# A change to a kernel

A Trainium2 kernel in raw Bass. Each change is traced through the code before it is run; then its result is given, and at the end why.

## The inputs

From the reference program:

~~~python
kernel_name = 'mk_adj_preln_d2_adj_512_a20f2c'
_drawn_inputs = setup_inputs
def setup_inputs(seed: int = 0):
    np.random.seed(seed)
    _w = jnp.asarray
    def _rec_inputs():
        import jax
        import jax.numpy as jnp
        _gk = jax.random.key(seed)
        x = -0.0002928 + 1 * jax.random.normal(jax.random.fold_in(_gk, 1), (4096, 512), jnp.float32)
        _a = jax.random.bernoulli(jax.random.fold_in(_gk, 2), 0.00390625, (4096, 4096))
        _a = jnp.logical_or(_a, jnp.swapaxes(_a, -1, -2))
        _a = jnp.logical_or(_a, jnp.eye(4096, dtype=bool))
        _af = _a.astype(jnp.float32)
        _af = _af * jax.random.uniform(jax.random.fold_in(_gk, 3), (4096, 4096), jnp.float32, 0.05, 1)
        adj = _af
        return x, adj
    x, adj = _rec_inputs()
    def _L0_gnn_setup():
        import jax, jax.numpy as jnp
        import numpy as np
        N = 8192
        D = 512
        key = jax.random.key(seed)
        k_h, k_a, k_q, k_k, k_v = jax.random.split(key, 5)
        H = jax.random.normal(k_h, (N, D), dtype=jnp.float32)
        A = jax.random.uniform(k_a, (N, N), dtype=jnp.float32)
        W_Q = jax.random.uniform(k_q, (D, D), dtype=jnp.float32)
        W_K = jax.random.uniform(k_k, (D, D), dtype=jnp.float32)
        W_V = jax.random.uniform(k_v, (D, D), dtype=jnp.float32)
        return {'H': H, 'A': A, 'W_Q': W_Q, 'W_K': W_K, 'W_V': W_V}
    _L0_gnn_all = _L0_gnn_setup()
    _L0_gnn_in = {k: v for k, v in _L0_gnn_all.items() if k in ('W_Q', 'W_K', 'W_V', )}
    del _L0_gnn_all
    def _L1_gnn_setup():
        import jax, jax.numpy as jnp
        import numpy as np
        N, DIN, F, H = (4096, 512, 64, 8)
        EPS = float(np.finfo(np.float64).eps)
        key = jax.random.key(seed)
        ks = jax.random.split(key, 6)
        scale_k = (6.0 / (DIN + F)) ** 0.5
        scale_a = (6.0 / (F + 1)) ** 0.5
        return {'x': jax.random.normal(ks[0], (N, DIN), jnp.float32), 'adj': jax.random.normal(ks[1], (N, N), jnp.float32), 'kernels': jax.random.uniform(ks[2], (H, DIN, F), jnp.float32, -scale_k, scale_k), 'attn_self': jax.random.uniform(ks[3], (H, F), jnp.float32, -scale_a, scale_a), 'attn_neigh': jax.random.uniform(ks[4], (H, F), jnp.float32, -scale_a, scale_a), 'biases': jnp.zeros((H, F), jnp.float32)}
    _L1_gnn_all = _L1_gnn_setup()
    _L1_gnn_in = {k: v for k, v in _L1_gnn_all.items() if k in ('kernels', 'attn_self', 'attn_neigh', 'biases', )}
    del _L1_gnn_all
    return {
        "x": x,
        "adj": adj,
        "L0_gnn_W_Q": _L0_gnn_in["W_Q"],
        "L0_gnn_W_K": _L0_gnn_in["W_K"],
        "L0_gnn_W_V": _L0_gnn_in["W_V"],
        "L1_gnn_kernels": _L1_gnn_in["kernels"],
        "L1_gnn_attn_self": _L1_gnn_in["attn_self"],
        "L1_gnn_attn_neigh": _L1_gnn_in["attn_neigh"],
        "L1_gnn_biases": _L1_gnn_in["biases"],
    }
def setup_inputs(seed=0):
    import zlib
    import numpy as np
    out = dict(_drawn_inputs(seed))
    spreads = {'L1_gnn_biases': (0.0, 0.8)}
    factors = {'L0_gnn_W_Q': 8.0,
     'L0_gnn_W_K': 7.871,
     'L1_gnn_kernels': 8.0,
     'L1_gnn_attn_self': 8.0,
     'L1_gnn_attn_neigh': 8.0}
    for name, (base, spread) in spreads.items():
        noise = np.random.default_rng([zlib.crc32(name.encode()), seed]).standard_normal(out[name].shape)
        drawn = base * np.exp(spread * noise) if base else spread * noise
        out[name] = jnp.asarray(drawn.astype(out[name].dtype))
    for name, factor in factors.items():
        out[name] = (out[name] * factor).astype(out[name].dtype)
    return out
~~~

## The kernel

This version passes the check below. Parts that the changes do not touch are left out, as marked.

~~~python
from contextlib import ExitStack
import numpy as np
import concourse.bass as bass
from concourse import mybir
ALU = mybir.AluOpType
ACT = mybir.ActivationFunctionType
AX = mybir.AxisListType
F32 = mybir.dt.float32
F16 = mybir.dt.float16
P = 128
N, D = 4096, 512
HEADS, F = 8, 64
BLOCKS = N // P
DT = D // P
CHUNK = 512
CHUNKS = N // CHUNK
TPC = CHUNK // P
LN_EPS = 1e-5
SUM_EPS = float(np.finfo(np.float64).eps)
P_SCALE = 2.0 ** 15
G_TOP = 1024.0
LEAST = 1e-30
M_TOP = 1024.0
W_TOP = 64.0
GROUPS = 2
GH = HEADS // GROUPS
PIECE_ROWS = 32
ROWS_USED = 18
NEAR_ONES, FAR_ONES = (1, 4, 6, 10, 15), (0, 3, 5, 9, 14)
# ... lines 30 to 36 stand in the diff
        self.number = 2 * pair + offset
        self.parity = offset % 2
        self.pair = pair + offset // 2
def ge(eng, sem, value):
    if isinstance(value, int) and value <= 0:
        return
    eng.wait_ge(sem, value)
def hold(eng, held):
    eng.sem_inc(held, 1)
def pipeline(eng, step, lag):
    def static(j):
        step(lambda k: RowBlock(j // 2, j % 2 - k) if 0 <= j - k < BLOCKS else None)
    for j in range(4):
        static(j)
    with eng.Fori(2, BLOCKS // 2) as pair:
        for offset in range(2):
            step(lambda k: RowBlock(pair, offset - k))
    for j in range(BLOCKS, BLOCKS + lag):
        static(j)
def open_allocator(nc, stack, prefix):
    def sb(name, shape, dt=F32):
        return stack.enter_context(nc.sbuf_tensor(prefix + name, shape, dt))
    def ps(name, shape=(P, CHUNK)):
        return stack.enter_context(nc.psum_tensor(prefix + name, list(shape), F32))
    def sem(name):
        return stack.enter_context(nc.semaphore(prefix + name))
    return sb, ps, sem
def make_identity(nc, ident):
    with nc.semaphore("ident_zeroed") as zeroed, nc.semaphore("ident_done") as done, nc.Block() as block:
        @block.gpsimd
        def _(pool):
            pool.memset(ident[:, :], 0.0).then_inc(zeroed, 1)
            pool.wait_ge(zeroed, 1)
            pool.affine_select(out=ident[:, :], in_=ident[:, :], compare_op=ALU.not_equal, fill=1.0,
                               base=0, pattern=[[-1, P]], channel_multiplier=1).then_inc(done, 1)
            pool.wait_ge(done, 1)
def prepare_weights(nc, ident, wqT, wkT, wv, wvT, m_parts, v_parts, m_unit, v_unit):
    with ExitStack() as stack:
        sb, ps, sem = open_allocator(nc, stack, "m_")
        wq_sb = sb("wq", [P, DT, D])
        wk_sb = sb("wk", [P, DT, D])
        wvT_sb = sb("wvT", [P, DT, D])
        wv_sb = sb("wv", [P, DT, D])
        m_sb = sb("m", [P, DT, D])
        m_top = sb("m_top", [P, 1])
        m_diagonal = sb("m_diagonal", [P, P])
        m_inverse = sb("m_inverse", [P, 1])
        top = sb("top", [P, DT])
        unit = sb("unit", [P, DT])
        diagonal = sb("diagonal", [P, DT, P])
        ones = sb("ones", [P, P])
        scale = sb("scale", [P, D])
        psM, psW, psTop = [ps("psM0"), ps("psM1")], ps("psW"), ps("psTop")
        m_step, m_spread, parts_step = sem("m_step"), sem("m_spread"), sem("parts_step")
        loaded, product, copied = sem("loaded"), sem("product"), sem("copied")
# ... lines 92 to 106 left out
        def _(pe):
            pe.wait_ge(loaded, 32)
            for rows in range(DT):
                ge(pe, copied, rows - 1)
                for t in range(DT):
                    mm = pe.matmul(psM[rows % 2][:, :], wq_sb[:, t, rows * P:(rows + 1) * P], wk_sb[:, t, :],
                                   start=(t == 0), stop=(t == DT - 1))
                mm.then_inc(product, 1)
            pe.wait_ge(ones_ready, 1)
            pe.wait_ge(diagonal_ready, DT)
            for t in range(DT):
                mm = pe.matmul(psW[:, t * P:(t + 1) * P], ones[:, :], diagonal[:, t, :], start=True, stop=True)
            mm.then_inc(spread, 1)
# ... lines 120 to 122 left out
        def _(act):
            for rows in range(DT):
                act.wait_ge(product, rows + 1)
                act.activation(m_sb[:, rows, :], psM[rows % 2][:, :], ACT.Copy).then_inc(copied, 1)
# ... lines 127 to 171 left out
def project_rows(nc, ident, rows, weights, res):
    with ExitStack() as stack:
        sb, ps, sem = open_allocator(nc, stack, "q_")
# ... lines 175 to 210 left out
        x_rows = rows.rearrange("(b p) d -> b p d", p=P)
        @block.sync
        def _(sp):
            def step(at):
                b = at(0)
                ge(sp, h_ready, b.number - 1)
                sp.dma_start(xin[:, b.parity, :], x_rows[b.number]).then_inc(x_loaded[b.parity], 16)
            pipeline(sp, step, 0)
        @block.scalar
        def _(act):
            def step(at):
# ... lines 222 to 225 left out
                if a:
# ... lines 227 to 229 left out
                    act.activation(hT[:, a.parity, 0, :], psT[a.parity][:, :], ACT.Copy).then_inc(hT_high, 1)
                if z:
                    act.wait_ge(v_ready, z.number + 1)
                    hold(act, held_v)
                    act.activation(res["v_hi"][:, z.number, :], psV[z.parity][:, :], ACT.Copy).then_inc(v_high, 1)
                if b:
                    act.wait_ge(norm_ready, b.number + 1)
                    ge(act, hT_ready, b.number - 1)
                    act.activation(h[:, b.parity, :], xin[:, b.parity, :], ACT.Relu,
                                   bias=shift[:, b.parity:b.parity + 1],
                                   scale=rstd[:, b.parity:b.parity + 1]).then_inc(h_ready, 1)
                if z:
                    act.wait_ge(gT_ready, z.number + 1)
                    ge(act, stored[z.parity], 16 * z.pair)
                    act.activation(gT[:, z.parity, 0, :], psG[:, :], ACT.Copy).then_inc(gT_high, 1)
            pipeline(act, step, 2)
        @block.tensor
        def _(pe):
            def product(ps, row, parts, ready):
                passes = ((0, 0), (0, 1), (1, 0))
                for i, (h_part, w_part) in enumerate(passes):
# ... lines 251 to 254 left out
                    for t in range(DT):
                        mm = pe.matmul(ps[row.parity][:, :], hT[:, row.parity, h_part, t * P:(t + 1) * P],
                                       parts[:, w_part, t, :], start=(i == 0 and t == 0),
                                       stop=(i == len(passes) - 1 and t == DT - 1))
                mm.then_inc(ready, 1)
            def step(at):
                a, z = at(1), at(2)
                if a:
                    pe.wait_ge(h_ready, a.number + 1)
                    ge(pe, hT_low, a.number - 1)
                    for t in range(DT):
                        mm = pe.transpose(psT[a.parity][:, t * P:(t + 1) * P], h[:, a.parity, t * P:(t + 1) * P],
                                          ident[:, :])
                    mm.then_inc(hT_ready, 1)
                if z:
# ... lines 270 to 273 left out
                    for t in range(DT):
                        mm = pe.transpose(psG[:, t * P:(t + 1) * P], gs[:, t * P:(t + 1) * P], ident[:, :])
                    mm.then_inc(gT_ready, 1)
# ... lines 277 to 281 left out
        def _(pool):
            def step(at):
                a, z = at(1), at(2)
                if a:
                    for part, (ready, kept) in enumerate(((hT_high, "hT_hi"), (hT_low, "hT_lo"))):
                        pool.wait_ge(ready, a.number + 1)
                        pool.tensor_copy(res[kept][:, :, a.number, :],
                                         hT[:, a.parity, part, :].rearrange("p (t q) -> p t q", t=DT)
                                         ).then_inc(hT_kept, 1)
                if z:
# ... lines 292 to 294 left out
                    pool.dma_start(res["g_dram"][z.number], gT[:, z.parity, :, :]).then_inc(stored[z.parity], 16)
# ... lines 296 to 301 left out
        def _(dve):
            SMALL = 6
            def variance(b):
                n = b.number
                dve.wait_ge(x_loaded[b.parity], 16 * (b.pair + 1))
                dve.bn_stats(stats[:, :], xin[:, b.parity, :]).then_inc(dve_stat, 1)
# ... lines 308 to 311 left out
                dve.tensor_scalar(var[:, :], mv[:, 1:2], LN_EPS, None, ALU.add).then_inc(var_ready, 1)
            def norm(b):
# ... lines 314 to 320 left out
                dve.tensor_scalar(corr[:, :], vrr[:, :], -0.5, 1.5, ALU.mult, ALU.add).then_inc(dve_stat, 1)
                dve.wait_ge(dve_stat, SMALL * n + 5)
                dve.tensor_tensor(rstd[:, b.parity:b.parity + 1], r0[:, :], corr[:, :], ALU.mult).then_inc(dve_stat, 1)
                dve.wait_ge(dve_stat, SMALL * n + 6)
                dve.scalar_tensor_tensor(out=shift[:, b.parity:b.parity + 1], in0=mv[:, 0:1], scalar=-1.0,
                                         in1=rstd[:, b.parity:b.parity + 1],
                                         op0=ALU.mult, op1=ALU.mult).then_inc(norm_ready, 1)
            def scale_g(z):
# ... lines 329 to 331 left out
                dve.tensor_reduce(gtop[:, :], psY[z.parity][:, :], AX.X, ALU.max,
# ... lines 333 to 341 left out
                dve.tensor_scalar(gs[:, :], psY[z.parity][:, :], ginv[:, :], None, ALU.mult).then_inc(gs_ready, 1)
            def split_hT(a):
                dve.wait_ge(hT_high, a.number + 1)
                dve.tensor_tensor(hT[:, a.parity, 1, :], psT[a.parity][:, :], hT[:, a.parity, 0, :],
                                  ALU.subtract).then_inc(hT_low, 1)
            def split_v(z):
                dve.wait_ge(v_high, z.number + 1)
                dve.tensor_tensor(res["v_lo"][:, z.number, :], psV[z.parity][:, :], res["v_hi"][:, z.number, :],
                                  ALU.subtract).then_inc(v_low, 1)
            def split_g(z):
                dve.wait_ge(gT_high, z.number + 1)
                dve.tensor_tensor(gT[:, z.parity, 1, :], psG[:, :], gT[:, z.parity, 0, :],
# ... lines 354 to 368 left out
def attend(nc, ident, res):
# ... lines 370 to 374 left out
    with ExitStack() as stack:
        sb, ps, sem = open_allocator(nc, stack, "a_")
# ... lines 377 to 417 left out
        def _(sp):
            def step(at):
                b, a = at(0), at(1)
                if b:
                    ge(sp, scores_ready, CHUNKS * (b.number - 1))
                    sp.dma_start(gT[:, b.parity, :, :], res["g_dram"][b.number]).then_inc(g_loaded[b.parity], 16)
                    for q in range(CHUNKS // 2):
                        ge(sp, scores_taken, CHUNKS * (b.number - 1) + 2 * q + 2)
                        cols = slice(2 * q * CHUNK, (2 * q + 2) * CHUNK)
                        sp.dma_start(adj[:, cols], adj_rows[b.number, :, cols]).then_inc(adj_loaded[q], 16)
                if a:
                    for q in range(TURNS):
                        cols = slice(q * TURN, (q + 1) * TURN)
# ... lines 431 to 439 left out
        def _(pool):
# ... lines 441 to 445 left out
            def store_flags(b, q):
# ... lines 447 to 453 left out
                pool.dma_start(mask_rows[q * STRIP // MC:(q + 1) * STRIP // MC, :, b.number, :
                                         ].rearrange("c p m -> p c m"),
                               flags[:, q % 2, :].rearrange("p (c m) -> p c m", m=MC)).then_inc(flags_stored[q % 2], 16)
# ... lines 457 to 476 left out
        def _(pe):
            def score(b, c):
                if c == 0:
                    pe.wait_ge(g_loaded[b.parity], 16 * (b.pair + 1))
                ge(pe, scores_taken, CHUNKS * b.number + c - 1)
                parts = [(g, t, hT) for t in range(DT) for g, hT in ((1, "hT_hi"), (0, "hT_lo"), (0, "hT_hi"))]
                for i, (g, t, hT) in enumerate(parts):
                    mm = pe.matmul(psS[c % 2][:, :], gT[:, b.parity, g, t * P:(t + 1) * P],
                                   res[hT][:, t, c * TPC:(c + 1) * TPC, :],
                                   start=(i == 0), stop=(i == len(parts) - 1))
                mm.then_inc(scores_ready, 1)
            def weighted_mean(a):
                ge(pe, mean_ready, a.number - 1)
                for k in range(BLOCKS):
                    if k % (TURN // P) == 0:
                        pe.wait_ge(pT_loaded[k // (TURN // P)], 32 * (a.number + 1))
                    for i, (pT, v) in enumerate(((pT_lo, "v_hi"), (pT_hi, "v_lo"), (pT_hi, "v_hi"))):
                        mm = pe.matmul(psU[a.parity][:, :], pT[:, k * P:(k + 1) * P], res[v][:, k, :],
                                       start=(k == 0 and i == 0), stop=(k == BLOCKS - 1 and i == 2))
                    if k % (TURN // P) == TURN // P - 1:
                        mm.then_inc(pT_used, 1)
# ... lines 498 to 506 left out
        def _(act):
            def step(at):
                b = at(0)
                if b:
                    act.wait_ge(neg_ready, b.number + 1)
                    act.activation(scores[:, :], scores[:, :], ACT.Exp, bias=neg_max[:, b.parity:b.parity + 1],
                                   accum_out=sums[:, b.parity:b.parity + 1]).then_inc(exp_ready, 1)
                    act.wait_ge(exp_ready, b.number + 1)
                    for q in range(TURNS):
                        cols = slice(q * TURN, (q + 1) * TURN)
# ... lines 517 to 520 left out
        def _(dve):
            def step(at):
                b, a = at(0), at(1)
                if b:
                    ge(dve, scores_taken, CHUNKS * (b.number - 1))
                    dve.tensor_copy(row_scale[:, b.parity:b.parity + 1], res["row_scale"][:, bass.ds(b.number, 1)]
                                    ).then_inc(scale_ready, 1)
                    dve.wait_ge(scale_ready, b.number + 1)
                for c in range(CHUNKS):
                    cols = slice(c * CHUNK, (c + 1) * CHUNK)
                    if b:
# ... lines 532 to 538 left out
                        dve.tensor_tensor_reduce(out=scores[:, cols], in0=psS[c % 2][:, :], in1=adj[:, cols],
                                                 scale=row_scale[:, b.parity:b.parity + 1], scalar=-3.0e38,
                                                 op0=ALU.mult, op1=ALU.max, accum_out=maxes[:, c:c + 1]
                                                 ).then_inc(scores_taken, 1)
                if b:
                    dve.wait_ge(scores_taken, CHUNKS * (b.number + 1))
                    dve.tensor_reduce(neg_max[:, b.parity:b.parity + 1], maxes[:, :], AX.X, ALU.max,
                                      negate=True).then_inc(neg_ready, 1)
                    for q in range(TURNS):
                        cols = slice(q * TURN, (q + 1) * TURN)
# ... lines 549 to 552 left out
                if a:
                    dve.wait_ge(exp_ready, a.number + 1)
                    dve.reciprocal(recip[:, :], sums[:, a.parity:a.parity + 1]).then_inc(recip_ready, 1)
# ... lines 556 to 559 left out
                    dve.scalar_tensor_tensor(out=x1_out[:, :], in0=psU[a.parity][:, :], scalar=recip[:, :],
# ... lines 561 to 565 left out
                    dve.tensor_tensor(x1_out[:, :], x1_out[:, :], x_in[:, :], ALU.add).then_inc(x1_ready, 1)
# ... lines 567 to 576 left out
def graph_rows(nc, ident, st, terms, res):
    XS = 4
    with ExitStack() as stack:
        sb, ps, sem = open_allocator(nc, stack, "g_")
# ... lines 581 to 604 left out
        def _(sp):
            for b in range(BLOCKS):
# ... lines 607 to 611 left out
                if b == XS - 1:
                    for i, name in enumerate(("attn_self", "attn_neigh")):
# ... lines 614 to 643 left out
        def _(dve):
            dve.tensor_scalar(var[:, :], moments[:, :, 1], LN_EPS, None, ALU.add).then_inc(var_ready, 1)
# ... lines 646 to 652 left out
            dve.tensor_scalar(corr[:, :], vrr[:, :], -0.5, 1.5, ALU.mult, ALU.add).then_inc(norm_step, 1)
# ... lines 654 to 659 left out
            for b in range(BLOCKS + 1):
                if b < BLOCKS:
# ... lines 662 to 666 left out
                    dve.tensor_reduce(st[:, 0, :, b], prod_self[:, :].rearrange("p (h f) -> p h f", h=HEADS),
                                      AX.X, ALU.add).then_inc(s_ready, 1)
                if b:
                    dve.wait_ge(neigh_ready, b)
                    dve.tensor_reduce(st[:, 1, :, b - 1],
                                      prod_neigh[:, (b - 1) % 2, :].rearrange("p (h f) -> p h f", h=HEADS),
                                      AX.X, ALU.add).then_inc(t_ready, 1)
# ... lines 674 to 676 left out
        def _(pe):
            def turn(b):
# ... lines 679 to 681 left out
                for t in range(DT):
                    mm = pe.transpose(psT[b % 2][:, t * P:(t + 1) * P], h[:, b % 2, t * P:(t + 1) * P], ident[:, :])
                mm.then_inc(hT_ready, 1)
            turn(0)
            pe.wait_ge(w_loaded, 16)
            for b in range(BLOCKS):
                if b + 1 < BLOCKS:
                    turn(b + 1)
# ... lines 690 to 692 left out
                for t in range(DT):
                    mm = pe.matmul(psY[b % 2][:, :], hT[:, b % 2, t * P:(t + 1) * P], wk1[:, t, :],
                                   start=(t == 0), stop=(t == DT - 1))
                mm.then_inc(y_ready, 1)
        @block.gpsimd
        def _(pool):
            pool.wait_ge(norm_step, 6)
            pool.memset(terms[:, :, :, ROWS_USED:PIECE_ROWS, :], 0.0).then_inc(filled, 1)
            for side, at in enumerate((NEAR_ONES, FAR_ONES)):
# ... lines 702 to 711 left out
def distance_terms(nc, ident, st, terms, res):
# ... lines 713 to 717 left out
    with ExitStack() as stack:
        sb, ps, sem = open_allocator(nc, stack, "d_")
# ... lines 720 to 739 left out
        psX = [stack.enter_context(nc.psum_tensor(f"d_psX{i}", [P, SPAN * P], F16)) for i in range(4)]
# ... lines 741 to 748 left out
        def rows(side, first, count=1, step=1):
# ... lines 750 to 766 left out
        def _(sp):
            for i in range(MASK_SLOTS):
                sp.dma_start(res["mask_tile"][:, i, :, :],
                             res["mask_dram"][0, :, i * MASK_BLOCKS:(i + 1) * MASK_BLOCKS, :]
                             ).then_inc(res["mask_loaded"][i], 16)
        @block.vector
        def _(dve):
# ... lines 774 to 797 left out
            dve.tensor_tensor(both[:, :, :], u[:, :, :], u_half[:, :, :], ALU.add).then_inc(piece, 1)
# ... lines 799 to 812 left out
            dve.tensor_tensor(rows(S, 3)[:, :, 0, :], by_head(square, S), by_head(square_half, S), ALU.subtract
                              ).then_inc(near_written, 1)
            dve.tensor_tensor(rows(S, 14)[:, :, 0, :], by_head(rest_two, S), by_head(rest_two_half, S), ALU.subtract
                              ).then_inc(near_written, 1)
            dve.tensor_tensor(rows(T, 4)[:, :, 0, :], by_head(square, T), by_head(square_half, T), ALU.subtract
                              ).then_inc(far_written, 1)
            dve.tensor_tensor(rows(T, 15)[:, :, 0, :], by_head(rest_two, T), by_head(rest_two_half, T), ALU.subtract
                              ).then_inc(far_written, 1)
            dve.tensor_scalar(rows(T, 2, 2, 6), spread_over(u_half, T, 2), -2.0, None, ALU.mult).then_inc(far_written, 1)
            dve.tensor_scalar(rows(T, 12)[:, :, 0, :], by_head(u_half, T), -2.0 * DOWN, None, ALU.mult
                              ).then_inc(far_written, 1)
            dve.tensor_scalar(rows(T, 7, 2, 6), spread_over(low_half, T, 2), -2.0, None, ALU.mult
                              ).then_inc(far_written, 1)
            dve.tensor_scalar(rows(T, 17)[:, :, 0, :], by_head(low_half, T), -2.0 * DOWN, None, ALU.mult
                              ).then_inc(far_written, 1)
            dve.tensor_scalar(rows(T, 11, 2, 5), spread_over(low_rest, T, 2), -2.0 * UP, None, ALU.mult
                              ).then_inc(far_written, 1)
            dve.tensor_copy(rows(T, 1)[:, :, 0, :], by_head(square_half, T)).then_inc(far_written, 1)
            dve.tensor_copy(rows(T, 6)[:, :, 0, :], by_head(rest_half, T)).then_inc(far_written, 1)
            dve.tensor_copy(rows(T, 10)[:, :, 0, :], by_head(rest_two_half, T)).then_inc(far_written, 1)
            for i in range(0, 4 * ROUNDS, 2):
                keep(dve.tensor_copy, dve, i, kept[0])
        @block.scalar
        def _(act):
            act.wait_ge(ones_ready, 1)
            act.activation(warm[:, :], ones[:, 0:1], ACT.Exp).then_inc(warmed, 1)
            act.wait_ge(piece, 8)
            act.activation(rows(S, 2, 2, 5), spread_over(u_half, S, 2), ACT.Copy).then_inc(near_written, 1)
            act.activation(rows(S, 11)[:, :, 0, :], by_head(u_half, S), ACT.Copy, scale=DOWN).then_inc(near_written, 1)
            act.activation(rows(S, 8, 2, 5), spread_over(low_half, S, 2), ACT.Copy).then_inc(near_written, 1)
            act.activation(rows(S, 16)[:, :, 0, :], by_head(low_half, S), ACT.Copy, scale=DOWN).then_inc(near_written, 1)
            act.activation(rows(S, 0)[:, :, 0, :], by_head(square_half, S), ACT.Copy).then_inc(near_written, 1)
            act.wait_ge(piece, 11)
            act.activation(rows(S, 12, 2, 5), spread_over(low_rest, S, 2), ACT.Copy, scale=UP).then_inc(near_written, 1)
            act.activation(rows(S, 5)[:, :, 0, :], by_head(rest_half, S), ACT.Copy).then_inc(near_written, 1)
            act.wait_ge(piece, 13)
            act.activation(rows(S, 9)[:, :, 0, :], by_head(rest_two_half, S), ACT.Copy).then_inc(near_written, 1)
            for i in range(1, 4 * ROUNDS, 2):
                keep(lambda out, in_: act.activation(out, in_, ACT.Copy), act, i, kept[1])
        @block.tensor
        def _(pe):
            pe.wait_ge(ones_ready, 1)
            pe.wait_ge(top_step, 2)
            pe.matmul(psTop[:, 0:P], ones[:, :], diagonal[:, :], start=True, stop=True).then_inc(spread, 1)
            pe.wait_ge(piece, 1)
            for i in range(4 * ROUNDS):
                side, group, part = place(i)
                if i == 0:
                    pe.wait_ge(near_written, NEAR_WRITES - 1)
                if i == 2 * ROUNDS:
                    pe.wait_ge(far_written, FAR_WRITES - 1)
                if i >= 4:
                    pe.wait_ge(kept[i % 2], (i - 4) // 2 + 1)
                for j in range(SPAN):
                    mm = pe.transpose(psX[i % 4][:, j * P:(j + 1) * P],
                                      terms[:, side, group * GH:(group + 1) * GH, :, part * SPAN + j
                                            ].rearrange("p a r -> p (a r)"), ident_half[:, :])
                mm.then_inc(turned, 1)
def aggregate(nc, ident, res):
    MT = MC // P
    HALF = MC // 2
    PAIRS = GH // 2
    PARTS = GROUPS * (N // MC)
    STEPS = PARTS * BLOCKS
    WS = 8
# ... lines 878 to 888 stand in the diff
        mask_tile, mask_loaded, mask_dram = res["mask_tile"], res["mask_loaded"], res["mask_dram"]
# ... lines 890 to 896 stand in the diff
        sumsT = sb("sumsT", [P, HALF])
        y = sb("y", [P, MT, GH * F])
        x1 = sb("x1", [P, MT, GH * F])
        recip = sb("recip", [P, MT, GH])
        psD = ps("psD", (P, GH * MC))
        psO = [ps(f"psO{i}") for i in range(PAIRS)]
        psR, psN = ps("psR"), ps("psN")
        const_ready, bias_loaded = sem("const_ready"), sem("bias_loaded")
# ... lines 905 to 911 stand in the diff
        block = stack.enter_context(nc.Block())
        near, far, feats = res["near"], res["far"], res["feats"]
        x1_view = res["x1_dram"].rearrange("(c t p) (g d) -> c g p t d", t=MT, p=P, g=GROUPS)
        y_view = res["out"].rearrange("(c t p) (g d) -> c g p t d", t=MT, p=P, g=GROUPS)
        def at(g):
            o, k = divmod(g, BLOCKS)
# ... lines 918 to 945 stand in the diff
        @block.sync
        def _(sp):
            for i in range(MASK_SLOTS, STEPS // MASK_BLOCKS):
                chunk, _, k = at(MASK_BLOCKS * i)
                sp.wait_ge(masked, MASK_BLOCKS * (i - MASK_SLOTS + 1))
                sp.dma_start(mask_tile[:, i % MASK_SLOTS, :, :], mask_dram[chunk, :, k:k + MASK_BLOCKS, :]
                             ).then_inc(mask_loaded[i % MASK_SLOTS], 16)
        @block.gpsimd
        def _(pool):
            pool.memset(pick[:, :, :], 0.0).then_inc(const_ready, 1)
            pool.wait_ge(const_ready, 1)
            pool.memset(pick[:, :, :].rearrange("p a r -> p (a r)")[:, 0::33], 1.0).then_inc(const_ready, 1)
            pool.dma_start(bias[:, :], res["biases"].partition_broadcast(P)).then_inc(bias_loaded, 16)
            def add(g):
                q, k = divmod(g, BLOCKS)
# ... lines 961 to 985 stand in the diff
            pool.wait_ge(y_stored, 16 * PARTS)
        @block.scalar
        def _(act):
            def weigh(g):
# ... lines 990 to 998 stand in the diff
                               ACT.Exp, scale=res["neg_unit"][:, :]).then_inc(exped, 1)
            def copy_out(q):
                if q:
                    act.wait_ge(nat_ready, MT * q)
# ... lines 1003 to 1016 stand in the diff
                slot, i = g % WS, g // MASK_BLOCKS
                dve.wait_ge(mask_loaded[i % MASK_SLOTS], 16 * (i // MASK_SLOTS + 1))
                dve.wait_ge(exped, g + 1)
                dve.scalar_tensor_tensor(out=w[:, slot, :, :],
                                         in0=mask_tile[:, i % MASK_SLOTS, g % MASK_BLOCKS, :
                                                       ].unsqueeze(1).broadcast_to([P, GH, MC]),
                                         scalar=0.0, in1=w[:, slot, :, :], op0=ALU.is_gt, op1=ALU.mult
                                         ).then_inc(masked, 1)
            def add(g):
                q, k = divmod(g, BLOCKS)
                total = dve_partial[:, :]
# ... lines 1028 to 1034 stand in the diff
                dve.wait_ge(dve_added, dve_adds(g) - 1)
                dve.tensor_tensor(total, total, w[:, g % WS, DVE_HEAD, :], ALU.add).then_inc(dve_added, 1)
            def divide(q, t):
                dve.wait_ge(nat_ready, MT * q + t + 1)
                sums = psN[:, PAIRS * P:PAIRS * P + GH]
                dve.tensor_scalar(recip[:, t, :], sums, SUM_EPS, None, ALU.add).then_inc(eps_added, 1)
                dve.wait_ge(eps_added, MT * q + t + 1)
                dve.reciprocal(recip[:, t, :], recip[:, t, :]).then_inc(recip_ready, 1)
                dve.wait_ge(recip_ready, MT * q + t + 1)
                if q:
                    dve.wait_ge(y_stored, 16 * q)
                dve.tensor_tensor(y[:, t, :].rearrange("p (a f) -> p a f", a=GH),
                                  psN[:, 0:PAIRS * P].rearrange("p (a f) -> p a f", a=GH),
                                  recip[:, t, :].unsqueeze(2).broadcast_to([P, GH, F]), ALU.mult
                                  ).then_inc(divided, 1)
            def add_bias(q):
                if q == 0:
                    dve.wait_ge(bias_loaded, 16)
                dve.wait_ge(divided, MT * (q + 1))
                group = q % GROUPS
                columns = bias[:, group * GH * F:(group + 1) * GH * F]
                dve.tensor_tensor(y[:, :, :], y[:, :, :], columns.unsqueeze(1).broadcast_to([P, MT, GH * F]), ALU.add
                                  ).then_inc(biased, 1)
            def add_x1(q):
                dve.wait_ge(x1_loaded, 16 * (q + 1))
                dve.wait_ge(biased, q + 1)
                dve.scalar_tensor_tensor(out=y[:, :, :], in0=y[:, :, :], scalar=0.0, in1=x1[:, :, :],
                                         op0=ALU.max, op1=ALU.add).then_inc(y_ready, 1)
            for half in range(2):
                dve.tensor_reduce(back[:, half, :],
                                  ident[:, :].rearrange("p (u h r) -> p h r u", u=2, h=2)[:, half, 0:GH, :],
                                  AX.X, ALU.add).then_inc(back_ready, 1)
# ... lines 1067 to 1073 stand in the diff
                t, off = divmod(k - TURN_AT - 1, TURN_EVERY)
                if off == 0 and 0 <= t < MT:
                    divide(q, t)
                if k == ADD_AT:
# ... lines 1078 to 1083 stand in the diff
            add_x1(PARTS - 1)
        @block.tensor
        def _(pe):
            def distances(g):
                chunk, group, k = at(g)
                if g:
                    pe.wait_ge(exped, g)
                for a in range(GH):
                    rows = slice(32 * a, 32 * a + ROWS_USED)
                    mm = pe.matmul(psD[:, a * MC:(a + 1) * MC], far[rows, group, k * P:(k + 1) * P],
                                   near[rows, group, chunk * MC:(chunk + 1) * MC], start=True, stop=True)
                mm.then_inc(dist_ready, 1)
            def gather(g):
                chunk, group, k = at(g)
                q, slot = g // BLOCKS, g % WS
                pe.wait_ge(masked, g + 1)
                for pair in range(PAIRS):
                    if k == 0 and q:
                        pe.wait_ge(outT_copied, (PAIRS + 1) * (q - 1) + pair + 1)
                    for i in range(2):
                        head = group * GH + 2 * pair + i
                        mm = pe.matmul(psO[pair][F * i:F * i + F, :], feats[:, k, F * head:F * head + F],
# ... lines 1106 to 1130 stand in the diff
                if MT * q + t:
                    pe.wait_ge(divided, MT * q + t)
                for i in range(PAIRS):
                    pe.transpose(psN[:, i * P:(i + 1) * P], outT[:, i, t * P:(t + 1) * P], ident[:, :])
                half, column = divmod(t * P, HALF)
                pe.matmul(psN[:, PAIRS * P:PAIRS * P + GH], sumsT[:, column:column + P], back[:, half, :],
                          start=True, stop=True).then_inc(nat_ready, 1)
            pe.wait_ge(const_ready, 2)
            pe.wait_ge(back_ready, 2)
            FIRST_SUMS = next(two for turn in sums_at for two in turn)
            for g in range(LEAD):
                distances(g)
            for g in range(STEPS):
                if g + LEAD < STEPS:
                    distances(g + LEAD)
                q, k = g // BLOCKS - 1, g % BLOCKS
                t, off = divmod(k - TURN_AT, TURN_EVERY)
# ... lines 1148 to 1153 stand in the diff
    g_dram = nc.dram_tensor("g_dram", [BLOCKS, P, 2, D], F16).ap()
    x1_dram = nc.dram_tensor("x1_dram", [N, D], F32).ap()
    mask_dram = nc.dram_tensor("mask_dram", [N // MC, P, BLOCKS, MC], I8).ap()
    with nc.sbuf_tensor("ident", [P, P], F32) as ident, nc.sbuf_tensor("moments", [P, 2 * BLOCKS], F32) as moments:
        make_identity(nc, ident)
        with ExitStack() as stack:
            def resident(name, shape, dt):
                return stack.enter_context(nc.sbuf_tensor(name, shape, dt))
            res = {"x": x, "adj": adj, "adjT": adjT, "mask_dram": mask_dram, "moments": moments, "g_dram": g_dram, "x1_dram": x1_dram,
                   "v_hi": resident("v_hi", [P, BLOCKS, D], F16), "v_lo": resident("v_lo", [P, BLOCKS, D], F16),
                   "v_unit": resident("v_unit", [P, D], F32),
                   "hT_hi": resident("hT_hi", [P, DT, BLOCKS, P], F16),
                   "hT_lo": resident("hT_lo", [P, DT, BLOCKS, P], F16),
                   "row_scale": resident("row_scales", [P, BLOCKS], F32)}
            with nc.sbuf_tensor("m_parts", [P, 2, DT, D], F16) as m_parts, \
                    nc.sbuf_tensor("v_parts", [P, 2, DT, D], F16) as v_parts, \
                    nc.sbuf_tensor("score_unit", [P, 1], F32) as m_unit, nc.semaphore("row_scale_ready") as ready:
                prepare_weights(nc, ident, wqT, wkT, wv, wvT, m_parts, v_parts, m_unit, res["v_unit"])
                project_rows(nc, ident, x, m_parts,
                             res | {"v_parts": v_parts, "m_unit": m_unit, "row_scale_ready": ready})
            attend(nc, ident, res)
        with ExitStack() as stack:
            def resident(name, shape, dt):
                return stack.enter_context(nc.sbuf_tensor(name, shape, dt))
            res = {"feats": resident("feats", [P, BLOCKS, HEADS * F], F32),
                   "near": resident("near", [P, GROUPS, N], F16), "far": resident("far", [P, GROUPS, N], F16),
                   "neg_unit": resident("neg_unit", [P, 1], F32),
                   "mask_tile": resident("mask_tile", [P, MASK_SLOTS, MASK_BLOCKS, MC], I8),
                   "mask_loaded": [stack.enter_context(nc.semaphore(f"mask_loaded{i}")) for i in range(MASK_SLOTS)],
                   "mask_dram": mask_dram,
                   "moments": moments, "x1_dram": x1_dram, "biases": biases, "out": out,
                   "w_dram": wk1, "attn_self": attn_self, "attn_neigh": attn_neigh}
            with nc.sbuf_tensor("st", [P, 2, HEADS, BLOCKS], F32) as st, \
                    nc.sbuf_tensor("terms", [P, 2, HEADS, PIECE_ROWS, BLOCKS], F16) as terms:
                graph_rows(nc, ident, st, terms, res)
                distance_terms(nc, ident, st, terms, res)
            aggregate(nc, ident, res)
def kernel(x, adj, L0_gnn_W_Q, L0_gnn_W_K, L0_gnn_W_V, L1_gnn_kernels, L1_gnn_attn_self, L1_gnn_attn_neigh,
           L1_gnn_biases):
    import concourse.bacc as bacc
    from concourse.bass_utils import run_bass_kernel_spmd
    def laid(a):
        return np.ascontiguousarray(np.asarray(a))
    arrays = {
        "x": laid(x), "adj": laid(adj), "adjT": laid(np.asarray(adj).T),
        "wqT": laid(np.asarray(L0_gnn_W_Q).T), "wkT": laid(np.asarray(L0_gnn_W_K).T),
        "wv": laid(L0_gnn_W_V), "wvT": laid(np.asarray(L0_gnn_W_V).T),
        "wk1": laid(np.asarray(L1_gnn_kernels).transpose(1, 0, 2).reshape(D, HEADS * F)),
        "attn_self": laid(L1_gnn_attn_self).reshape(-1), "attn_neigh": laid(L1_gnn_attn_neigh).reshape(-1),
        "biases": laid(L1_gnn_biases).reshape(-1),
    }
    nc = bacc.Bacc("TRN2", target_bir_lowering=False, num_devices=1)
    args = [nc.dram_tensor(name, a.shape, F32, kind="ExternalInput").ap() for name, a in arrays.items()]
    out = nc.dram_tensor("out", (N, D), F32, kind="ExternalOutput").ap()
# ... lines 1208 to 1210 left out
~~~

## The check

Each version is built for the chip and then run in the instruction-level simulator with its race detector on. The run must end, and the outputs must be finite and agree with the reference within bounds. A version can fail by a data race, a semaphore race, a deadlock, NaN or inf, wrong values, a read of memory that it has not written, or a refusal by the build. The simulator fills memory that was never written with NaN and refuses most reads of bytes that still belong to an earlier tile. The race detector takes semaphore waits and drains, with what follows from them, as order. Queue order serves between TensorE's matmuls and transposes, except in the row-tile case below; on another engine it does not order a compute instruction's write after an earlier compute instruction's read, whatever the distance. It also counts as data races, when nothing orders them, two engines on one PSUM bank and 32-partition quadrant, reads included; two matmuls from different row tiles of one tiling mode into one bank and quadrant; and two Pool instructions in which different Q7 cores both read or both write the same 16 partitions, the cores being counted from each operand's start partition. A wait on an engine's compute instruction covers its earlier compute instructions. Most reads of SBUF or PSUM bytes last written under another tensor's name are refused, padding included.

## Change 1, to the kernel above

~~~diff
--- before.py
+++ after.py
@@ -30,7 +30,7 @@
 UNIT_TOP = 64.0
 MC = CHUNK
 MASK_SLOTS = 2
-MASK_BLOCKS = 8
+MASK_BLOCKS = 4
 I8 = mybir.dt.int8
 class RowBlock:
     def __init__(self, pair, offset):
@@ -878,11 +878,10 @@
     LEAD = 3
     TURN_AT, TURN_EVERY = 4, 6
     DMA_HEADS = 2, 3
-    DMA_ENDS = BLOCKS - 4
     CHAINS = 3
     DVE_HEAD = 1
-    DVE_ENDS = BLOCKS - 2
     LINGER = 3
+    FLUSH_AT = 2
     ADD_AT = TURN_AT + TURN_EVERY * MT
     with ExitStack() as stack:
         sb, ps, sem = open_allocator(nc, stack, "w_")
@@ -890,7 +889,7 @@
         w = sb("w", [P, WS, GH, MC])
         pick = sb("pick", [P, GH, 32])
         back = sb("back", [P, 2, GH])
-        partial = sb("partial", [P, CHAINS, 2, MC])
+        partial = sb("partial", [P, 2, CHAINS, 2, MC])
         dve_partial = sb("dve_partial", [P, MC])
         bias = sb("bias", [P, HEADS * F])
         outT = sb("outT", [P, PAIRS, MC])
@@ -905,7 +904,7 @@
         dist_ready, exped, masked, w_used = sem("dist_ready"), sem("exped"), sem("masked"), sem("w_used")
         mixed, outT_copied = sem("mixed"), sem("outT_copied")
         back_ready = sem("back_ready")
-        dve_added = sem("dve_added")
+        dve_added, flushed = sem("dve_added"), sem("flushed")
         dma_added = [sem(f"dma_added{i}") for i in range(CHAINS)]
         nat_ready, eps_added, recip_ready, divided = sem("nat_ready"), sem("eps_added"), sem("recip_ready"), sem("divided")
         biased, x1_loaded, y_ready, y_stored = sem("biased"), sem("x1_loaded"), sem("y_ready"), sem("y_stored")
@@ -918,28 +917,23 @@
             return o // GROUPS, o % GROUPS, k
         def dma_adds(g, chain):
             q, k = divmod(g, BLOCKS)
-            in_part = (DMA_ENDS - chain + CHAINS - 1) // CHAINS
-            return 16 * (in_part * q + (min(k, DMA_ENDS - 1) - chain + CHAINS) // CHAINS)
+            in_part = (BLOCKS - chain + CHAINS - 1) // CHAINS
+            return 16 * (in_part * q + (k - chain + CHAINS) // CHAINS)
         def dve_adds(g):
             q, k = divmod(g, BLOCKS)
-            taken = min((k + 1) // 2, DVE_ENDS // 2)
-            return (DVE_ENDS // 2 - 1) * q + (max(taken - 1, 1) if taken else 0)
+            taken = (k + 1) // 2
+            return (BLOCKS // 2 - 1) * q + (max(taken - 1, 1) if taken else 0)
         def on_tensor(k):
-            return [a for a in range(GH) if not (k < DMA_ENDS and a in DMA_HEADS)
-                    and not (k < DVE_ENDS and k % 2 and a == DVE_HEAD)]
+            return [a for a in range(GH) if a not in DMA_HEADS and not (k % 2 and a == DVE_HEAD)]
         def sums_of_part():
             waiting, turns = [], []
             for k in range(BLOCKS):
                 waiting += [(k, a) for a in on_tensor(k)]
                 turns.append([])
-                while len(waiting) >= 2:
+                while k > FLUSH_AT and len(waiting) >= 2 and len(turns[k]) < 2:
                     turns[k].append(waiting[:2])
                     waiting = waiting[2:]
-            waiting += [(BLOCKS, DVE_HEAD)]
-            waiting += [(BLOCKS + 1 + i, a) for i in range(CHAINS) for a in DMA_HEADS]
-            while waiting:
-                turns[-1].append(waiting[:2])
-                waiting = waiting[2:]
+            assert not waiting
             assert all(k - unit[0] <= LINGER for k in range(BLOCKS - 1) for two in turns[k] for unit in two)
             return turns
         sums_at = sums_of_part()
@@ -961,25 +955,24 @@
                 chain = k % CHAINS
                 pool.wait_ge(masked, g + 1)
                 if k < CHAINS:
-                    if q:
-                        pool.wait_ge(w_used, BLOCKS * q)
-                    pool.dma_start(partial[:, chain, :, :], w[:, g % WS, DMA_HEADS[0]:GH, :]
+                    if q >= 2:
+                        pool.wait_ge(flushed, q - 1)
+                    pool.dma_start(partial[:, q % 2, chain, :, :], w[:, g % WS, DMA_HEADS[0]:GH, :]
                                    ).then_inc(dma_added[chain], 16)
                     return
                 pool.wait_ge(dma_added[chain], dma_adds(g, chain) - 16)
-                pool.dma_start(partial[:, chain, :, :], w[:, g % WS, DMA_HEADS[0]:GH, :], accum_op=ALU.add
+                pool.dma_start(partial[:, q % 2, chain, :, :], w[:, g % WS, DMA_HEADS[0]:GH, :], accum_op=ALU.add
                                ).then_inc(dma_added[chain], 16)
             for q in range(PARTS):
-                for k in range(ADD_AT + 3 if q else DMA_ENDS):
-                    if k < DMA_ENDS:
-                        add(q * BLOCKS + k)
+                for k in range(ADD_AT + 3 if q else BLOCKS):
+                    add(q * BLOCKS + k)
                 if q:
                     pool.wait_ge(y_ready, q)
                     chunk, group, _ = at((q - 1) * BLOCKS)
                     pool.dma_start(y_view[chunk, group], y[:, :, :]).then_inc(y_stored, 16)
                 chunk, group, _ = at(q * BLOCKS)
                 pool.dma_start(x1[:, :, :], x1_view[chunk, group]).then_inc(x1_loaded, 16)
-                for k in range(ADD_AT + 3 if q else DMA_ENDS, DMA_ENDS):
+                for k in range(ADD_AT + 3 if q else BLOCKS, BLOCKS):
                     add(q * BLOCKS + k)
             pool.wait_ge(y_ready, PARTS)
             pool.dma_start(y_view[chunk, group], y[:, :, :]).then_inc(y_stored, 16)
@@ -990,9 +983,8 @@
                 slot = g % WS
                 if g >= WS:
                     act.wait_ge(w_used, g - WS + 1 + LINGER)
-                    if (g - WS) % BLOCKS < DMA_ENDS:
-                        chain = (g - WS) % BLOCKS % CHAINS
-                        act.wait_ge(dma_added[chain], dma_adds(g - WS, chain))
+                    chain = (g - WS) % BLOCKS % CHAINS
+                    act.wait_ge(dma_added[chain], dma_adds(g - WS, chain))
                     act.wait_ge(dve_added, dve_adds(g - WS))
                 act.wait_ge(dist_ready, g + 1)
                 act.activation(w[:, slot, :, :], psD[:, :].rearrange("p (a m) -> p a m", a=GH),
@@ -1003,14 +995,18 @@
                 for i in range(PAIRS):
                     act.wait_ge(mixed, PAIRS * q + i + 1)
                     act.activation(outT[:, i, :], psO[i][:, :], ACT.Copy).then_inc(outT_copied, 1)
-                act.wait_ge(w_used, BLOCKS * (q + 1))
+            def copy_sums(q):
+                act.wait_ge(flushed, q + 1)
                 act.activation(sumsT[:, :], psR[:, 0:HALF], ACT.Copy).then_inc(outT_copied, 1)
             for g in range(STEPS):
                 weigh(g)
                 q, behind = divmod(g - LEAD, BLOCKS)
                 if behind == BLOCKS - 1 and q >= 0:
                     copy_out(q)
+                if behind == FLUSH_AT and q >= 1:
+                    copy_sums(q - 1)
             copy_out(PARTS - 1)
+            copy_sums(PARTS - 1)
         @block.vector
         def _(dve):
             def mask(g):
@@ -1028,7 +1024,7 @@
                 dve.wait_ge(masked, g + 1)
                 if k == 3:
                     if q:
-                        dve.wait_ge(w_used, BLOCKS * q)
+                        dve.wait_ge(flushed, q)
                     dve.tensor_tensor(total, w[:, (g - 2) % WS, DVE_HEAD, :], w[:, g % WS, DVE_HEAD, :], ALU.add
                                       ).then_inc(dve_added, 1)
                     return
@@ -1067,7 +1063,7 @@
             for g in range(STEPS):
                 mask(g)
                 q, k = g // BLOCKS - 1, g % BLOCKS
-                if k % 2 == 0 and 4 <= k <= DVE_ENDS:
+                if k % 2 == 0 and g and k != 2:
                     add(g - 1)
                 if q < 0:
                     continue
@@ -1078,6 +1074,7 @@
                     add_bias(q)
                 if k == ADD_AT + 1:
                     add_x1(q)
+            add(STEPS - 1)
             for t in range(MT):
                 divide(PARTS - 1, t)
             add_bias(PARTS - 1)
@@ -1106,25 +1103,26 @@
                                        w[:, slot, 2 * pair + i, :], start=(k == 0), stop=(k == BLOCKS - 1))
                     if k == BLOCKS - 1:
                         mm.then_inc(mixed, 1)
-                for turn, two in enumerate(sums_at[k]):
+                for two in sums_at[k]:
                     for u, (block_of, a) in enumerate(two):
-                        if block_of == BLOCKS:
-                            pe.wait_ge(dve_added, dve_adds(g))
-                            source = dve_partial[:, :]
-                        elif block_of > BLOCKS:
-                            chain = block_of - BLOCKS - 1
-                            pe.wait_ge(dma_added[chain], dma_adds(g, chain))
-                            source = partial[:, chain, a - DMA_HEADS[0], :]
-                        else:
-                            source = w[:, (g - k + block_of) % WS, a, :]
                         if two is FIRST_SUMS and u == 0 and q:
                             pe.wait_ge(outT_copied, (PAIRS + 1) * q)
-                        for half in range(2):
-                            rows = slice(32 * (2 * u + half), 32 * (2 * u + half) + 32)
-                            mm = pe.matmul(psR[rows, 0:HALF], pick[:, a, :], source[:, half * HALF:(half + 1) * HALF],
-                                           start=(two is FIRST_SUMS), skip_group_check=True,
-                                           stop=(k == BLOCKS - 1 and turn == len(sums_at[k]) - 1))
+                        mm = half_sums(u, a, w[:, (g - k + block_of) % WS, a, :], start=(two is FIRST_SUMS))
                 mm.then_inc(w_used, 1)
+            def half_sums(u, a, source, start=False, stop=False):
+                for half in range(2):
+                    rows = slice(32 * (2 * u + half), 32 * (2 * u + half) + 32)
+                    mm = pe.matmul(psR[rows, 0:HALF], pick[:, a, :], source[:, half * HALF:(half + 1) * HALF],
+                                   start=start, stop=stop, skip_group_check=True)
+                return mm
+            def flush(q):
+                last = q * BLOCKS + BLOCKS - 1
+                for chain in range(CHAINS):
+                    pe.wait_ge(dma_added[chain], dma_adds(last, chain))
+                    for u, a in enumerate(DMA_HEADS):
+                        half_sums(u, a, partial[:, q % 2, chain, a - DMA_HEADS[0], :], stop=(chain == CHAINS - 1 and u == 1))
+                pe.wait_ge(dve_added, dve_adds(last))
+                half_sums(0, DVE_HEAD, dve_partial[:, :], stop=True).then_inc(flushed, 1)
             def turn_back(q, t):
                 if t == 0:
                     pe.wait_ge(outT_copied, (PAIRS + 1) * (q + 1))
@@ -1148,6 +1146,9 @@
                 if q >= 0 and off == 0 and 0 <= t < MT:
                     turn_back(q, t)
                 gather(g)
+                if q >= 0 and k == FLUSH_AT:
+                    flush(q)
+            flush(PARTS - 1)
             for t in range(MT):
                 turn_back(PARTS - 1, t)
 def program(nc, x, adj, adjT, wqT, wkT, wv, wvT, wk1, attn_self, attn_neigh, biases, out):
~~~

### Trace

1. The diff, in order:
- `MASK_BLOCKS` 8 → 4: shape of `mask_tile`, indices of `mask_loaded`.
- `DMA_ENDS` and `DVE_ENDS` go; `FLUSH_AT = 2` comes.
- `partial` gains a leading axis of 2.
- New semaphore `flushed`.
- `dma_adds`, `dve_adds` and `on_tensor` now cover all 32 blocks; `sums_of_part` is rescheduled.
- Pool `add`: wait on `w_used` replaced by `flushed` for q >= 2; buffer index `q % 2`; loops reach block 31.
- ACT: unconditional `dma_added` wait; `copy_sums` split from `copy_out`.
- DVE: first add of a part waits on `flushed`; adds run at k=0 too, with a last `add(STEPS - 1)`.
- PE: `half_sums`, `flush`, calls at k=2 and at the end.

2. Mask ring. The preload fills slots 0 and 1 with blocks 0-3 and 4-7. The sync loop starts at i=2, waits `masked` >= 4, and loads chunk 0, k=8. DVE at g=8 has i=2, slot 0, and waits for 32. The last i is 127 (STEPS=512), k=28. Each slot's reload follows its last mask, so this ring closes.

3. Space in `aggregate`, bytes per partition: feats 65536, near and far 32768, neg_unit 4, mask_tile 4096, ident 512, moments 256, w 65536, pick 512, back 32, partial 24576, dve_partial 2048, bias 2048, outT 4096, sumsT 1024, y 4096, x1 4096, recip 64. The total is 211300. The Trainium skill (SBUF) puts about 208 KiB, 212992 bytes, within use. That leaves about 1,500 bytes, enough for small padding.

4. `sums_of_part` by hand. At k=0,1,2 five units wait and no turn is made. k=3 makes six; two turns take (0,0),(0,1),(1,0),(2,0), with the oldest at distance 3 = `LINGER`. k=4 takes the remaining four. k=5 leaves one; k=6 leaves one; k=7 and k=8 leave none. The pattern repeats every four blocks: k=29 leaves one, k=30 one, k=31 none. Both asserts hold.

5. PSUM `psR`. `FIRST_SUMS` is the first pair at k=3; its four matmuls cover quadrants 0-3 with `start` once each. `flush(q-1)` runs after `gather` at k=2, so it adds before the next start clears the bits. Is psR copied before that start? The k=3 matmul waits `outT_copied` >= 3q. ACT gives two counts in `copy_out(q-1)`, and the third in `copy_sums(q-1)` after `act.wait_ge(flushed, q)`. Order closed. At k=0..2 and 5, `mm` is the gather's own matmul, and at k=31 the sums' matmul is distinct from the one carrying `mixed`.

6. Can ACT and PE deadlock there? `copy_sums(q-1)` follows `weigh(32q+5)`. Its distances are issued by PE at step 32q+2, before `gather` and `flush`. `flush` needs the last adds of part q-1, whose masks are older. At k=3 PE issues distances(32q+6), needing only weigh(32q+5). `turn_back` at k=4 waits 3(q+1) in terms of its finished part, the same third count. No cycle appears.

7. DVE counts. k=1,2,3,4 give 1; k=5 gives 2; k=31 gives 15, and `BLOCKS // 2 - 1` is 15. Adds occur at k=4,6,...,30 and at the next part's k=0: fifteen. `add` at k=3 waits `flushed` >= q, meaning PE has read `dve_partial`. That flush needs only masks through 32q+2, while DVE has reached mask(32q+4). Closed.

8. Output pipeline. For q >= 1 Pool issues adds 0-30, waits `y_ready` >= q, stores y, loads x1, then adds block 31. `add_x1(q-1)` runs at k=29 on DVE and needs the x1 load from the end of part q-1. Nothing there waits on block 31. `sumsT` is rewritten only after the earlier `copy_out` waited `nat_ready`, so the old matmuls with `back` have read it.

9. DMA chains. Counts: chain 0 has blocks 0,3,...,30 (11), chain 1 has 1,...,31 (11), chain 2 has 2,...,29 (10). For k >= 3 the line `pool.wait_ge(dma_added[chain], dma_adds(g, chain) - 16)` leaves one DMA per semaphore in flight. What holds for k < 3? The removed `pool.wait_ge(w_used, BLOCKS * q)` came after PE had waited for every chain's final count in gather 31, so the previous part's last DMA had landed. The replacement:
   `if q >= 2: pool.wait_ge(flushed, q - 1)`
   covers flush(q-2) only, the previous user of the same half of `partial`. The bytes are protected; the semaphore is a separate matter.

10. Run part 1, chain 0. Block 30 of part 0 is issued as an accumulate incrementing `dma_added[0]` from 160 to 176. Next on this chain is g=32, k=0: Pool waits `masked` >= 33, then issues the DMA into `partial[:, 1, 0]`, incrementing the same semaphore towards 192. Does `masked` >= 33 imply 176? mask(32) waits exped 33, and weigh(32) waits for block g-8=24 only: `dma_adds(24, 0)` = 144. Pool's earlier waits on this chain reach 160, before block 30. Chain 0 semaphore waits on ACT for block 30 come at weigh(38). So nothing orders 176 before the new DMA.

11. Chain 1 is alike: block 31 raises 160 to 176 and g=33 follows two adds later, with weigh(33) having covered block 25. Chain 2: block 29 raises 144 to 160, g=34 is issued after weigh(34) covered block 26. For q >= 2, `flushed` >= q-1 proves only the final counts of part q-2, so the gap recurs in each part.

12. Which waits suffer? `flush(0)` has `pe.wait_ge(dma_added[0], 176)`, and weigh(38) waits for the same value. The Trainium skill (DMA) states that 16 engines finish independently, each posting +1, and that two DMAs in flight sharing a semaphore let a wait pass before the earlier one has landed. Eight engines posting for both DMAs lift 160 to 176 while the other eight still owe block 30's data. Issue on one Pool queue does not bar this, as engines are not ordered among themselves. Different increments can thus meet the wait at 176. `flush` could read an unfinished `partial[:, 0, 0]`, and weigh(38) could overwrite a `w` slot still being read; both follow from the same loss.

13. Does another wait close it? `x1_loaded` and `y_ready` precede block 31 on Pool or concern other DMAs. Part 0's x1 load is issued without waiting for a chain. The k=3 add waits 192, after both DMAs are already out. Nothing closes it.

14. Weighing: space, sum scheduling, PSUM starts and the new DVE order all hold. The fault is at the first part boundary, independent of data: two unordered DMAs increment `dma_added[chain]` while PE and ACT wait for the value between them. The forecast is a semaphore race; a data race on `partial` or `w` is its consequence and ranks second.

Verdict before the run: it fails with a semaphore race (chance of passing: 8 in 100).

### Result

The version failed with a semaphore race.

~~~text
SemaphoreRace: Activation (I-6986) waits for semaphore $219 w_dma_added2 >= 160, which can be met by Pool (I-5323) (incremented it to 160) and also by Pool (I-5336) (incremented it to 176): on hardware the wait may pass after either.
~~~

## Trying a fix

Steps 10 to 12 found it; the message shows chain 2. I-5323 is block 29 of part 0, raising `w_dma_added2` to 160; I-5336 is block 2 of part 1, raising it to 176. I-6986 is ACT's wait before slot reuse. Pool must await each chain's previous total.

~~~diff
--- before.py
+++ after.py
@@ -956,4 +956,6 @@
                 pool.wait_ge(masked, g + 1)
                 if k < CHAINS:
+                    if q:
+                        pool.wait_ge(dma_added[chain], dma_adds(g, chain) - 16)
                     if q >= 2:
                         pool.wait_ge(flushed, q - 1)
~~~

For k < CHAINS, `dma_adds(g, chain) - 16` is the total of earlier parts: 176, 176 and 160 at part 1. Each boundary increment now follows all those that the PE and ACT waits count. The awaited DMAs are already issued, so no cycle is added, and no space or count changes. `flushed` still guards reuse of each half of `partial`. The remaining risk is a second fault hidden behind this one, perhaps in the deferred sums. Chance of passing: 90 in 100.

The patched version passed the check.

The run confirms that waiting for each chain's previous total removes the semaphore race and uncovers no second fault under this check; the patched version was not run on a chip. It cures the fault. It gives up, at a part boundary, the overlap of one chain's last accumulate with its next copy, but keeps the two halves of `partial` and the late flush.

## Why change 1 failed

The deciding rule comes from the Trainium skill on DMA: engines finish independently, so two DMAs in flight on one semaphore can fill each other's count. Among DMAs on one semaphore, an increment that a wait did not count is safe only when ordered after the wait or after the increments it counted. Before the change, `pool.wait_ge(w_used, BLOCKS * q)` gave the second order, since PE had awaited every chain's final count. A chip is exposed too: ACT could overwrite slot 5 while block 29's DMA still reads it (not run).

The trace in hindsight. Steps 9 to 11 decided it, and their figures hold. Step 12 picked chain 0 and weigh(38) at 176 as its example; the reported wait is the same fault at weigh(37), value 160. Step 5's list "At k=0..2 and 5" is incomplete: blocks 9, 13, 17, 21, 25 and 29 also make no sums turn, which changes nothing. The secondary hazards on `partial` and `w` are gone in the patched version, where every wait on a chain counts DMAs that landed before the chain's next one was issued. Its pass also supports the simulator side of the closings on sums and deadlock.

To carry over. When double buffering removes a wait between rounds of DMAs, check the completion semaphore as well as the bytes: if old and new rounds share it, the new round's increments must be ordered after every wait that counts only the old round's, or after the old increments that such a wait counts. Waiting for the old round's final count before issuing the new round's first DMA does this.
